# A change to a kernel

A Trainium2 kernel in Tile. Each change is traced through the code before it is run; then its result is given, and at the end why.

## The inputs

From the reference program:

~~~python
kernel_name = 'mk_cond_seq_d1_seqx_r2_a9e13e'
_drawn_inputs = setup_inputs
def setup_inputs(seed: int=0):
    np.random.seed(seed)
    _w = jnp.asarray
    def _rec_inputs():
        import jax
        import jax.numpy as jnp
        _rk = jax.random.key(seed)
        x = 7.22e-05 + 1 * jax.random.normal(jax.random.fold_in(_rk, 1), (2, 2048, 512), jnp.float32)
        _lenS = 2048 - jax.random.randint(jax.random.fold_in(_rk, 7), (2,), 0, max(1, 2048 // 4) + 1, jnp.int32)
        _lenS2 = 2048 - jax.random.randint(jax.random.fold_in(_rk, 8), (2,), 0, max(1, 2048 // 4) + 1, jnp.int32)
        cond_1024 = 0.0061147 + 1.02565 * jax.random.normal(jax.random.fold_in(_rk, 11), (2, 512), jnp.float32)
        return (x, cond_1024)
    x, cond_1024 = _rec_inputs()
    def _L0_cond_setup():
        import jax, jax.numpy as jnp
        import numpy as np
        DIM = 512
        FF_MULT = 2
        EPS = 1e-06
        def _ln(x):
            mu = jnp.mean(x, axis=-1, keepdims=True)
            var = jnp.mean(jnp.square(x - mu), axis=-1, keepdims=True)
            return (x - mu) * jax.lax.rsqrt(var + EPS)
        key = jax.random.key(seed)
        ks = jax.random.split(key, 12)
        b, n, d = (4, 1024, DIM)
        h = FF_MULT * d
        s = lambda fan_in: 1.0 / np.sqrt(fan_in)
        return {'x': jax.random.normal(ks[0], (b, n, d), jnp.float32), 't': jax.random.normal(ks[1], (b, d), jnp.float32), 'ada_w': jax.random.normal(ks[2], (d, 6 * d), jnp.float32) * s(d), 'ada_b': jnp.zeros((6 * d,), jnp.float32), 'ssm_w1': jax.random.normal(ks[3], (d, d), jnp.float32) * s(d), 'ssm_b1': jnp.zeros((d,), jnp.float32), 'ssm_w2': jax.random.normal(ks[4], (d, d), jnp.float32) * s(d), 'ssm_b2': jnp.zeros((d,), jnp.float32), 'ff_w1': jax.random.normal(ks[5], (d, h), jnp.float32) * s(d), 'ff_b1': jnp.zeros((h,), jnp.float32), 'ff_w2': jax.random.normal(ks[6], (h, d), jnp.float32) * s(h), 'ff_b2': jnp.zeros((d,), jnp.float32)}
    _L0_cond_all = _L0_cond_setup()
    _L0_cond_in = {k: v for k, v in _L0_cond_all.items() if k in ('ada_w', 'ada_b', 'ssm_w1', 'ssm_b1', 'ssm_w2', 'ssm_b2', 'ff_w1', 'ff_b1', 'ff_w2', 'ff_b2')}
    del _L0_cond_all
    return {'x': x, 'cond_1024': cond_1024, 'L0_cond_ada_w': _L0_cond_in['ada_w'], 'L0_cond_ada_b': _L0_cond_in['ada_b'], 'L0_cond_ssm_w1': _L0_cond_in['ssm_w1'], 'L0_cond_ssm_b1': _L0_cond_in['ssm_b1'], 'L0_cond_ssm_w2': _L0_cond_in['ssm_w2'], 'L0_cond_ssm_b2': _L0_cond_in['ssm_b2'], 'L0_cond_ff_w1': _L0_cond_in['ff_w1'], 'L0_cond_ff_b1': _L0_cond_in['ff_b1'], 'L0_cond_ff_w2': _L0_cond_in['ff_w2'], 'L0_cond_ff_b2': _L0_cond_in['ff_b2']}
def setup_inputs(seed=0):
    import zlib
    import numpy as np
    out = dict(_drawn_inputs(seed))
    spreads = {'L0_cond_ada_b': (0.0, 0.1),
     'L0_cond_ssm_b1': (0.0, 0.1),
     'L0_cond_ssm_b2': (0.0, 0.1),
     'L0_cond_ff_b1': (0.0, 0.1),
     'L0_cond_ff_b2': (0.0, 0.1)}
    factors = {}
    for name, (base, spread) in spreads.items():
        noise = np.random.default_rng([zlib.crc32(name.encode()), seed]).standard_normal(out[name].shape)
        drawn = base * np.exp(spread * noise) if base else spread * noise
        out[name] = jnp.asarray(drawn.astype(out[name].dtype))
    for name, factor in factors.items():
        out[name] = (out[name] * factor).astype(out[name].dtype)
    return out
~~~

## The kernel

This version passes the check below.

~~~python
from contextlib import ExitStack
import concourse.bass as bass
import concourse.tile as tile
from concourse import mybir
from concourse._compat import with_exitstack
from concourse.masks import make_identity
F32 = mybir.dt.float32
AF = mybir.ActivationFunctionType
ALU = mybir.AluOpType
EPS = 1e-06
HK_A = [
    (1, '-', 1, 0),
    (11, 'n', 10, 11),
    (3, '+', 3, 1),
    (27, '+', 11, 1),
    (26, '-', 27, 8),
    (25, '+', 13, 15),
    (25, '-', 25, 12),
    (24, '-', 27, 2),
    (23, '-', 3, 24),
    (8, '+', 8, 23),
    (8, '+', 0, 8),
    (22, '-', 12, 26),
    (21, 'n', 1, 22),
    (22, '+', 2, 22),
    (9, '-', 9, 11),
    (20, '-', 6, 27),
    (10, '+', 6, 10),
    (19, '-', 9, 10),
    (19, 'n', 26, 19),
    (0, '-', 4, 0),
    (23, '-', 23, 0),
    (4, '+', 4, 27),
    (27, '-', 6, 19),
    (2, '-', 27, 2),
    (5, '+', 5, 11),
    (5, '-', 5, 4),
    (27, '+', 19, 25),
    (27, '-', 27, 5),
    (18, '+', 15, 1),
    (14, '+', 14, 15),
    (15, '-', 21, 14),
    (6, '-', 6, 11),
    (14, '-', 14, 27),
    (7, 'n', 7, 6),
    (6, '+', 7, 27),
    (6, 'n', 23, 6),
    (13, '-', 13, 5),
]
HK_B = [
    (23, '-', 4, 6),
    (22, '-', 0, 23),
    (21, '+', 1, 3),
    (20, '-', 21, 22),
    (19, '-', 7, 21),
    (18, '-', 5, 21),
    (17, '+', 3, 23),
    (16, '-', 18, 23),
    (15, '-', 19, 16),
    (14, '-', 17, 15),
    (13, '-', 20, 14),
    (0, '+', 0, 16),
    (12, '-', 6, 21),
    (11, '+', 2, 23),
    (1, '+', 1, 12),
    (10, '-', 11, 20),
    (9, '-', 12, 10),
    (8, '-', 16, 9),
    (2, '-', 2, 3),
    (7, '-', 6, 7),
]
HK_P = [
    (5, True, 26, 20, ((5, -1), (7, 1))),
    (3, True, 25, 3, ((5, 1), (7, 1))),
    (0, True, 12, 22, ((6, 1),)),
    (2, True, 1, 13, ((1, -1), (7, -1))),
    (5, False, 8, 21, ((1, 1),)),
    (0, False, 21, 0, ((7, 1),)),
    (1, True, 3, 19, ((1, 1),)),
    (2, False, 20, 15, ((3, -1),)),
    (0, False, 22, 18, ((1, 1),)),
    (3, False, 19, 17, ((5, -1),)),
    (2, False, 10, 14, ((5, 1),)),
    (5, False, 23, 12, ((3, 1),)),
    (0, False, 24, 16, ((0, 1),)),
    (1, True, 11, 8, ((0, -1), (2, -1))),
    (5, False, 4, 10, ((2, 1),)),
    (0, False, 2, 23, ((4, -1), (5, -1))),
    (3, False, 27, 1, ((3, 1),)),
    (5, False, 0, 9, ((0, 1),)),
    (1, False, 9, 11, ((4, 1),)),
    (4, True, 18, 14, ()),
    (3, False, 5, 2, ((2, 1),)),
    (0, False, 6, 6, ((2, 1),)),
    (4, False, 15, 5, ((7, -1),)),
    (3, False, 14, 4, ()),
    (0, False, 7, 7, ((3, 1),)),
    (3, False, 13, 11, ((6, 1),)),
]
HK_BANK = {5: "y", 2: "x", 3: "v", 0: "x", 1: "y", 4: "v"}
@with_exitstack
def kernel_body(
    ctx: ExitStack,
    tc: tile.TileContext,
    x: bass.AP,
    cond: bass.AP,
    ada_w: bass.AP,
    ada_b: bass.AP,
    w1: bass.AP,
    b1: bass.AP,
    w2: bass.AP,
    b2: bass.AP,
    fw1: bass.AP,
    fb1: bass.AP,
    fw2: bass.AP,
    fb2: bass.AP,
    out: bass.AP,
):
    nc = tc.nc
    P = 128
    B, N, D = x.shape
    H = fw1.shape[1]
    KD = D // P
    KH = H // P
    C = 4
    TB = C * P
    HT = TB // 2
    NBLK = B * N // TB
    PER_B = N // TB
    NADA = ada_w.shape[1] // D
    const = ctx.enter_context(tc.tile_pool(name="const", bufs=1))
    big = ctx.enter_context(tc.tile_pool(name="big", bufs=8))
    sums = ctx.enter_context(tc.tile_pool(name="sums", bufs=4))
    work = ctx.enter_context(tc.tile_pool(name="work", bufs=1))
    small = ctx.enter_context(tc.tile_pool(name="small", bufs=3))
    ps_t = ctx.enter_context(tc.tile_pool(name="ps_t", bufs=2, space=bass.MemoryType.PSUM))
    ps_g = ctx.enter_context(tc.tile_pool(name="ps_g", bufs=2, space=bass.MemoryType.PSUM))
    ctx.enter_context(tc.manual_schedule())
    x_blk = x.flatten_outer_dims().rearrange("(i p c) d -> i p c d", p=P, c=C)
    out_blk = out.flatten_outer_dims().rearrange("(i p c) d -> i p c d", p=P, c=C)
    G = 32
    IDLE = 5
    R_COND, R_ADA = 0, B * KD
    R_B1 = R_ADA + NADA * KD
    R_FB1 = R_B1 + KD
    ROWS = R_FB1 + KH
    def big_tile(name):
        return big.tile([P, KD, D], F32, tag="big", name=name)
    xs = {}
    def load_x(i, pieces=1):
        xs[i] = big_tile(f"x_{i}")
        for s in range(pieces):
            c = slice(s * C // pieces, (s + 1) * C // pieces)
            nc.sync.dma_start(out=xs[i][:, c, :], in_=x_blk[i][:, c, :])
    ada = {}
    def load_ada(g):
        ada[g] = big_tile(f"ada_{g}")
        nc.sync.dma_start(
            out=ada[g], in_=ada_w[:, g * D : (g + 1) * D].rearrange("(k p) n -> p k n", p=P)
        )
    def load_w(name, w, t=None, eng=nc.sync):
        if t is None:
            t = const.tile([P, w.shape[0] // P, w.shape[1]], F32, tag=name, name=name)
        eng.dma_start(out=t, in_=w.rearrange("(k p) n -> p k n", p=P))
        return t
    def load_row(t, row):
        nc.sync.dma_start(out=t, in_=row.unsqueeze(0).to_broadcast([P, D]))
        return t
    brows = big_tile("brows")
    rows = brows[:ROWS, 2, :P]
    nc.scalar.dma_start(out=rows[R_COND:R_ADA, :], in_=cond.rearrange("b (k p) -> (b k) p", p=P))
    nc.scalar.dma_start(out=rows[R_ADA:R_B1, :], in_=ada_b.rearrange("(k p) -> k p", p=P))
    nc.scalar.dma_start(out=rows[R_B1:R_FB1, :], in_=b1.rearrange("(k p) -> k p", p=P))
    nc.scalar.dma_start(out=rows[R_FB1:ROWS, :], in_=fb1.rearrange("(k p) -> k p", p=P))
    ident = const.tile([P, P], F32, tag="ident", name="ident")
    make_identity(nc, ident)
    load_x(0, 2)
    load_ada(0)
    load_ada(1)
    w1_sb = load_w("w1", w1)
    load_ada(2)
    nc.gpsimd.memset(brows[:, :2, :], 0.0)
    for n, g in enumerate((2, 5)):
        nc.scalar.dma_start(
            out=brows[:B, n, :], in_=ada_b[g * D : (g + 1) * D].unsqueeze(0).to_broadcast([B, D])
        )
    w2_sb = load_w("w2", w2)
    b2_bc = work.tile([P, D], F32, tag="gb", name="gb2_0", bufs=2)
    load_row(b2_bc, b2)
    load_x(1)
    load_ada(3)
    load_ada(4)
    fw1_sb = load_w("fw1", fw1)
    mods = {}
    def modulation(g0, part):
        g = g0 + part
        pa = ps_g.tile([P, D], F32, tag="x", name=f"pada_{g}")
        w = ada[g].rearrange("p k (n m q) -> p k m n q", n=KD, q=G)
        for k in range(KD):
            for m in range(P // G):
                nc.tensor.matmul(
                    pa[m * G : (m + 1) * G, :P],
                    silu[:, k, :],
                    w[:, k, m],
                    start=(k == 0),
                    stop=(k == KD - 1),
                    tile_position=(0, m * G),
                    skip_group_check=True,
                )
        turned = pa[:, P : 2 * P]
        nc.vector.transpose(turned, pa[:, :P])
        turned = turned.rearrange("p (n q) -> p n q", n=KD)
        m = const.tile([P, KD, B], F32, tag=f"mod_{g0}_{part}", name=f"mod_{g0}_{part}")
        bias = colsT[:, R_ADA + g * KD : R_ADA + (g + 1) * KD]
        nc.vector.tensor_tensor(m, turned[:, :, :B], bias.unsqueeze(2).to_broadcast([P, KD, B]), ALU.add)
        mods[g0, part] = m
    gate, gate_rows = {}, {}
    def rows_of_gates(g):
        pa = ps_g.tile([P, D], F32, tag="x", name=f"pada_{g}")
        for k in range(KD):
            nc.tensor.matmul(
                pa[k * G : (k + 1) * G, :],
                silu[:, k, :],
                ada[g][:, k, :],
                start=True,
                stop=True,
                tile_position=(0, k * G),
            )
        r = work.tile([P, D], F32, tag="grows", name=f"grows_{g}", bufs=2)
        nc.vector.tensor_tensor(r, pa, brows[:, (2, 5).index(g), :], ALU.add)
        gate_rows[g] = r
    def make_gate(g, b):
        pg = ps_t.tile([P, D], F32, tag="t", name=f"pgate_{g}_{b}")
        nc.tensor.matmul(pg, pick_bc[:, b, :], gate_rows[g], start=True, stop=True)
        gate[g, b] = pg
    def quarters(lo, hi, a, b):
        return {"11": lo[:, :, a], "12": hi[:, :, a], "21": lo[:, :, b], "22": hi[:, :, b]}
    def sums_of_first(q, s, eng):
        return [
            lambda: eng.tensor_tensor(s[1], q["11"], q["21"], ALU.subtract),
            lambda: eng.tensor_tensor(q["21"], q["21"], q["22"], ALU.add),
            lambda: eng.tensor_tensor(s[0], q["21"], q["11"], ALU.subtract),
            lambda: eng.tensor_tensor(s[2], q["12"], s[0], ALU.subtract),
        ]
    def sums_of_second(q, s, eng, last=None):
        last = last or eng
        return [
            lambda: eng.tensor_tensor(s[1], q["22"], q["12"], ALU.subtract),
            lambda: eng.tensor_tensor(q["12"], q["12"], q["11"], ALU.subtract),
            lambda: eng.tensor_tensor(s[0], q["22"], q["12"], ALU.subtract),
            lambda: last.tensor_tensor(s[2], q["21"], s[0], ALU.subtract),
        ]
    def first_operands(q, s):
        return {"P1": q["11"], "P2": q["12"], "P3": s[2], "P4": q["22"], "P5": q["21"], "P6": s[0], "P7": s[1]}
    def second_operands(q, s):
        return {"P1": q["11"], "P2": q["21"], "P3": q["22"], "P4": s[2], "P5": q["12"], "P6": s[0], "P7": s[1]}
    def thirds(t):
        return [t[:, j] for j in range(3)]
    def weight_of_first(name, w_sb):
        K, M = w_sb.shape[1], w_sb.shape[2]
        tile_s = const.tile([P, 3, K // 2, M // 2], F32, tag=f"{name}_s", name=f"{name}_s")
        s = thirds(tile_s)
        lo, hi = w_sb[:, : K // 2, :], w_sb[:, K // 2 :, :]
        q = quarters(lo, hi, slice(0, M // 2), slice(M // 2, M))
        return first_operands(q, s), sums_of_first(q, s, nc.gpsimd), tile_s
    w2_s, fw2_s = [
        const.tile([P, 3, w.shape[0] // P // 2, D // 2], F32, tag=f"{n}_s", name=f"{n}_s")
        for n, w in (("w2", w2), ("fw2", fw2))
    ]
    def weight_of_second(w_sb, s, gt, engs):
        K = w_sb.shape[1]
        def fold(k):
            engs[k % len(engs)].tensor_tensor(w_sb[:, k, :], w_sb[:, k, :], gt, ALU.mult)
        ops = [lambda k=k: fold(k) for k in range(K)]
        lo, hi = w_sb[:, : K // 2, :], w_sb[:, K // 2 :, :]
        q = {
            "11": lo[:, :, : D // 2],
            "12": lo[:, :, D // 2 :],
            "21": hi[:, :, : D // 2],
            "22": hi[:, :, D // 2 :],
        }
        s = thirds(s)
        return second_operands(q, s), ops + sums_of_second(q, s, nc.gpsimd)
    Q = P // C
    ORDER = ("P1", "P2", "P6", "P5", "P7", "P3", "P4")
    BANK = {"P1": "y", "P6": "y", "P7": "y", "P4": "y", "P2": "x", "P5": "v", "P3": "v"}
    def group(name, kdim, lhs, rhs, after, hooks, parted=(), order=ORDER):
        ps = {}
        for p in order:
            b = BANK[p]
            fresh = b not in ps
            apart = p in parted
            if fresh:
                ps[b] = [
                    ps_g.tile([P, 2, HT], F32, tag=b, name=f"p{b}_{name}_{n}") for n in range(1 + apart)
                ]
            for j in range(2):
                for k in range(kdim):
                    nc.tensor.matmul(
                        ps[b][j * apart][:, j, :],
                        lhs(p, j, k),
                        rhs(p, j, k),
                        start=(fresh and j * (not apart) == 0 and k == 0),
                        stop=(p in ("P2", "P3", "P4") and k == kdim - 1),
                        skip_group_check=True,
                    )
                if apart:
                    after(p, {b: ps[b][j]}, slice(j, j + 1))
            if not apart:
                after(p, {b: ps[b][0]}, slice(0, 2))
            for op in hooks.get(p, ()):
                op()
    def hook(hooks, places, ops):
        for n, op in enumerate(ops):
            hooks.setdefault(places[min(n, len(places) - 1)], []).append(op)
    class Norm:
        def __init__(self, i, which):
            self.i, self.which, self.name = i, which, f"{which}_{i}"
            self.xn = {}
        def stats(self):
            n = self.name
            self.mv = small.tile([P, C, nc.vector.BN_AGGR_DIM], F32, tag="mv", name=f"mv{n}")
            def op(c):
                st = small.tile([P, nc.vector.BN_STATS_DIM], F32, tag="st", name=f"st{n}_{c}")
                nc.vector.bn_stats(st, xs[self.i][:, c, :])
                nc.vector.bn_aggr(self.mv[:, c, :], st)
            return [lambda c=c: op(c) for c in range(C)]
        def scales(self, on_dve=False):
            n, v = self.name, nc.gpsimd
            ve = small.tile([P, C], F32, tag="ve", name=f"ve{n}")
            v.tensor_scalar(ve, self.mv[:, :, 1], EPS, None, ALU.add)
            r = small.tile([P, C], F32, tag="r", name=f"r{n}")
            v.tensor_tensor(r, ve, minus_half, ALU.pow)
            e = small.tile([P, C], F32, tag="e", name=f"e{n}")
            self.rstd = small.tile([P, C], F32, tag="rstd", name=f"rstd{n}")
            self.nmr = small.tile([P, C], F32, tag="nmr", name=f"nmr{n}")
            if on_dve:
                v = nc.vector
                v.tensor_tensor(e, r, ve, ALU.mult)
                v.scalar_tensor_tensor(e, e, -0.5, r, ALU.mult, ALU.mult)
                v.scalar_tensor_tensor(self.rstd, e, 1.5, r, ALU.add, ALU.mult)
                v.scalar_tensor_tensor(self.nmr, self.mv[:, :, 0], -1.0, self.rstd, ALU.mult, ALU.mult)
                return
            v.tensor_tensor(e, r, r, ALU.mult)
            v.tensor_tensor(e, e, ve, ALU.mult)
            v.tensor_scalar(e, e, -0.5, 1.5, ALU.mult, ALU.add)
            v.tensor_tensor(self.rstd, r, e, ALU.mult)
            v.tensor_tensor(self.nmr, self.mv[:, :, 0], self.rstd, ALU.mult)
            v.tensor_scalar(self.nmr, self.nmr, -1.0, None, ALU.mult)
        def blocks(self):
            return work.tile([P, C, KD, C, Q], F32, tag="blocks", name=f"blocks{self.name}")
        def normal(self, c, eng=None, on_pe=False):
            if c == 0:
                self.nT = big_tile(f"nT{self.name}")
                self.xn = self.blocks().rearrange("p m k c q -> p m (k c q)") if on_pe else self.nT
            t = self.xn[:, c, :]
            x_c = xs[self.i][:, c, :]
            if eng is None:
                nc.scalar.activation(
                    t, x_c, AF.Identity, bias=self.nmr[:, c : c + 1], scale=self.rstd[:, c : c + 1]
                )
            else:
                eng.tensor_scalar(
                    t, x_c, self.rstd[:, c : c + 1], self.nmr[:, c : c + 1], ALU.mult, ALU.add
                )
        def turn(self, c):
            if c == 0:
                self.bl = self.blocks()
            nc.vector.transpose(
                self.bl[:, :, :, c, :].rearrange("p m k q -> p k m q"),
                self.nT[:, c, :].rearrange("p (k m q) -> p k m q", k=KD, m=C),
            )
        def move(self, engs=(nc.sync,), part=range(C)):
            for a in range(C):
                for m in part:
                    engs[m % len(engs)].dma_start(
                        out=self.nT[m * Q : (m + 1) * Q, a, :],
                        in_=self.bl[a * Q : (a + 1) * Q, m].rearrange("p k c q -> p (k c q)"),
                    )
        def transpose(self, k, pt=None):
            if pt is None:
                pt = ps_t.tile([P, TB], F32, tag="t", name=f"pt{self.name}_{k}")
            for c in range(C):
                nc.tensor.transpose(
                    pt[:, c * P : (c + 1) * P], self.xn[:, c, k * P : (k + 1) * P], ident
                )
            return pt
        def modulate(self, k, pt=None, eng=None):
            b = self.i // PER_B
            g0 = 0 if self.which == 1 else 3
            shift, scale = [mods[g0, part][:, k, b : b + 1] for part in range(2)]
            dst = self.nT.rearrange("p a (k c q) -> p a k c q", k=KD, c=C)[:, :, k]
            src = dst if pt is None else pt.rearrange("p (c a q) -> p a c q", c=C, a=C)
            if pt is None:
                dst = src = self.nT[:, :, k * P : (k + 1) * P]
            if eng is None:
                nc.scalar.activation(dst, src, AF.Identity, bias=shift, scale=scale)
            else:
                eng.tensor_scalar(dst, src, scale, shift, ALU.mult, ALU.add)
        def turned(self, on_dve=()):
            return [
                lambda k=k: self.modulate(k, self.transpose(k), nc.vector if k in on_dve else None)
                for k in range(KD)
            ]
        def moved(self, engs=(None,)):
            return [lambda k=k: self.modulate(k, eng=engs[k % len(engs)]) for k in range(KD)]
        def registers(self):
            h = self.nT.rearrange("p a (k h r) -> p a k h r", k=KD, h=2)
            return [h[:, :, k, col] for k in range(KD) for col in range(2)] + [
                forms[:, n] for n in range(16)
            ]
        def summed(self, eng, last=None):
            s = thirds(sums.tile([P, 3, C, KD // 2, HT // C], F32, tag="s", name=f"nS{self.name}"))
            h = self.nT.rearrange("p a (k h r) -> p a k h r", k=KD, h=2)
            lo, hi = h[:, :, : KD // 2], h[:, :, KD // 2 :]
            q = {
                "11": lo[:, :, :, 0],
                "12": lo[:, :, :, 1],
                "21": hi[:, :, :, 0],
                "22": hi[:, :, :, 1],
            }
            self.ops = second_operands(q, s)
            return sums_of_second(q, s, eng, last)
    def hidden(name, rhs, wops, bT, func, lo, hi, g, hooks, order=ORDER):
        m0 = 2 * g
        half = bT.shape[1] // 2
        def part(h, col):
            return h[:, m0 : m0 + 2, col * HT : (col + 1) * HT]
        s1, u2, s5 = part(lo, 0), part(lo, 1), part(hi, 1)
        def bias(r):
            cols = bT[:, r * half + m0 : r * half + m0 + 2]
            return cols.unsqueeze(2).to_broadcast([P, 2, HT])
        def after(p, ps, _):
            if p == "P1":
                nc.vector.tensor_tensor(s1, ps["y"], bias(0), ALU.add)
            elif p == "P2":
                nc.vector.tensor_tensor(s1, ps["x"], s1, ALU.add)
                nc.scalar.activation(s1, s1, func)
            elif p == "P6":
                nc.vector.tensor_tensor(u2, ps["y"], bias(0), ALU.add)
            elif p == "P5":
                nc.vector.tensor_tensor(s5, ps["v"], bias(1), ALU.add)
            elif p == "P7":
                nc.vector.tensor_tensor(s5, ps["y"], s5, ALU.add)
                nc.scalar.activation(s5, s5, func)
            elif p == "P3":
                nc.vector.tensor_tensor(u2, ps["v"], u2, ALU.add)
                nc.scalar.activation(u2, u2, func)
            else:
                for j in range(2):
                    nc.scalar.activation(
                        hi[:, m0 + j, :HT], ps["y"][:, j, :], func, bias=bT[:, half + m0 + j : half + m0 + j + 1]
                    )
        group(
            name,
            KD // 2,
            lambda p, j, k: wops[p][:, k, (m0 + j) * P : (m0 + j + 1) * P],
            lambda p, j, k: rhs[p][:, :, k, :].rearrange("p a (c q) -> p c a q", q=Q),
            after,
            hooks,
            order=order,
        )
    def residual(name, i, hops, wops, kdim, hooks, last=False, order=ORDER):
        xt = xs[i]
        F = D // 2
        q = {
            "11": xt[:, 0:2, :F],
            "12": xt[:, 0:2, F:],
            "21": xt[:, 2:4, :F],
            "22": xt[:, 2:4, F:],
        }
        dest = {"P1": "11", "P2": "11", "P6": "12", "P5": "22", "P7": "22", "P3": "12", "P4": "21"}
        def after(p, ps, js):
            d = q[dest[p]][:, js]
            nc.vector.tensor_tensor(d, ps[BANK[p]][:, js], d, ALU.add)
            if last and p in ("P7", "P4"):
                s = slice(2 + js.start, 2 + js.stop)
                f = slice(F, D) if p == "P7" else slice(0, F)
                nc.sync.dma_start(out=out_blk[i][:, s, f], in_=xt[:, s, f])
        parted = ("P1", "P6", "P7", "P4") if last else ()
        group(name, kdim, hops, lambda p, j, k: wops[p][:, k, :], after, hooks, parted, order)
    def biases(i, gb):
        return [
            lambda c=c: nc.gpsimd.tensor_tensor(xs[i][:, c, :], xs[i][:, c, :], gb, ALU.add)
            for c in range(C)
        ]
    def gate_bias(g, b, row, name):
        t = load_row(work.tile([P, D], F32, tag="gb", name=name, bufs=2), row)
        return t, lambda: nc.vector.tensor_tensor(t, gate[g, b], t, ALU.mult)
    def store(i, half):
        s = slice(half * C // 2, (half + 1) * C // 2)
        nc.sync.dma_start(out=out_blk[i][:, s, :], in_=xs[i][:, s, :])
    forms = const.tile([P, 16, C, HT // C], F32, tag="forms", name="forms")
    hA_0 = forms[:, :8].rearrange("p n a r -> p (n a r)").rearrange("p (k t) -> p k t", k=KD)
    def sums_of_registers(program, reg, engs):
        def op(n, d, f, a, b):
            eng = engs[n % len(engs)]
            if f == "n":
                nc.vector.scalar_tensor_tensor(reg[d], reg[a], -1.0, reg[b], ALU.mult, ALU.subtract)
            else:
                eng.tensor_tensor(reg[d], reg[a], reg[b], ALU.add if f == "+" else ALU.subtract)
        return [lambda z=(n,) + step: op(*z) for n, step in enumerate(program)]
    class First:
        def __init__(self, i, rhs, hooks, order=ORDER, hA=None):
            if hA is None:
                hA = big_tile(f"hA_{i}")
            self.i, self.lo, self.hi = i, hA[:, : KD // 2, :], hA[:, KD // 2 :, :]
            hidden(f"hA_{i}", rhs, w1_ops, b1T, AF.Gelu, self.lo, self.hi, 0, hooks, order)
        def summed(self, eng):
            s = thirds(sums.tile([P, 3, KD // 2, HT], F32, tag="s", name=f"hSA_{self.i}"))
            q = quarters(self.lo, self.hi, slice(0, HT), slice(HT, TB))
            self.ops = first_operands(q, s)
            return sums_of_first(q, s, eng)
        def __call__(self, p, j, k):
            return self.ops[p][:, k, j * P : (j + 1) * P]
    class Second:
        def __init__(self, i):
            self.i, self.lo, self.hi = i, big_tile(f"hClo_{i}"), big_tile(f"hChi_{i}")
            self.parts = {}
        def group(self, g, rhs, hooks):
            hidden(f"hC_{self.i}_{g}", rhs, fw1_ops, fb1T, AF.Gelu_apprx_tanh, self.lo, self.hi, g, hooks)
        def products(self, fa, fb, hooks):
            ends = {b: n for n, (b, *_) in enumerate(HK_P)}
            starts = [(n, b) for n, (b, fresh, *_) in enumerate(HK_P) if fresh]
            stops = set(ends.values())
            for n, b in starts:
                stops |= {max([m for m in range(n) if HK_P[m][0] == b], default=ends[b])}
            ps = {
                b: ps_g.tile([P, 2, HT], F32, tag=tag, name=f"p{tag}_hC_{self.i}_{b}")
                for b, tag in HK_BANK.items()
            }
            left = [sum(d == r for (*_, rs) in HK_P for r, _ in rs) for d in range(8)]
            fresh_dest, done = set(range(8)), []
            def dest(d):
                f, col = d // 2, d % 2
                h = (self.lo, self.hi)[f // 2]
                return h[:, 2 * (f % 2) : 2 * (f % 2) + 2, col * HT : (col + 1) * HT]
            def activate():
                for d in done:
                    for j in range(2):
                        h = dest(d)[:, j]
                        m = 2 * (d // 2) + j
                        nc.scalar.activation(h, h, AF.Gelu_apprx_tanh, bias=fb1T[:, m : m + 1])
                done.clear()
            for n, (b, fresh, ra, rb, reads) in enumerate(HK_P):
                for j in range(2):
                    nc.tensor.matmul(
                        ps[b][:, j, :],
                        fa[ra][:, j * P : (j + 1) * P],
                        fb[rb].rearrange("p a (c q) -> p c a q", q=Q),
                        start=(fresh and j == 0),
                        stop=(n in stops),
                        skip_group_check=True,
                    )
                for d, sign in reads:
                    if d not in fresh_dest:
                        op = ALU.add if sign > 0 else ALU.subtract
                        nc.vector.tensor_tensor(dest(d), dest(d), ps[b], op)
                for d, sign in reads:
                    if d in fresh_dest:
                        nc.scalar.activation(dest(d), ps[b], AF.Identity, scale=float(sign))
                        fresh_dest.discard(d)
                activate()
                for d, _ in reads:
                    left[d] -= 1
                    if not left[d]:
                        done.append(d)
                for op in hooks.get(n, ()):
                    op()
            activate()
        def summed(self, g, eng):
            s = thirds(sums.tile([P, 3, 2, HT], F32, tag="s", name=f"hSC_{self.i}_{g}"))
            r = slice(2 * g, 2 * g + 2)
            q = quarters(self.lo[:, r, :], self.hi[:, r, :], slice(0, HT), slice(HT, TB))
            self.parts[g] = first_operands(q, s)
            return sums_of_first(q, s, eng)
        def __call__(self, p, j, k):
            return self.parts[k // 2][p][:, k % 2, j * P : (j + 1) * P]
    def run(ops):
        for op in ops:
            op()
    EARLY, ALL = ("P1", "P2", "P6", "P5", "P7"), ORDER
    FIRST = ("P1", "P2", "P5", "P6", "P7", "P3", "P4")
    n1 = {0: Norm(0, 1), 1: Norm(1, 1)}
    minus_half = const.tile([P, C], F32, tag="minus_half", name="minus_half")
    nc.gpsimd.memset(minus_half, -0.5)
    silu = const.tile([P, KD, G], F32, tag="silu", name="silu")
    nc.gpsimd.memset(silu, 0.0)
    unread = small.tile([P, C], F32, tag="unread", name="unread", bufs=1)
    nc.scalar.activation(unread, minus_half, AF.Silu)
    colsT = const.tile([P, ROWS], F32, tag="colsT", name="colsT")
    pt = ps_t.tile([P, 512], F32, tag="t", name="rowsT")
    b1T = colsT[:, R_B1:R_FB1]
    fb1T = colsT[:, R_FB1:ROWS]
    idle = ps_g.tile([P, C, P], F32, tag="v", name="idle")
    for n in range(IDLE):
        if n == IDLE - 1:
            nc.tensor.transpose(pt[:, :ROWS], rows, ident[:ROWS, :ROWS])
        nc.tensor.matmul(
            idle, ident, ident.unsqueeze(1).to_broadcast([P, C, P]), start=True, stop=True
        )
    run(n1[0].stats())
    nc.vector.tensor_copy(colsT, pt[:, :ROWS])
    nc.scalar.activation(
        silu[:, :, :B].rearrange("p k b -> p b k"),
        colsT[:, R_COND:R_ADA].rearrange("p (b k) -> p b k", b=B),
        AF.Silu,
    )
    for g in (1, 4):
        rows_g = colsT[:, R_ADA + g * KD : R_ADA + (g + 1) * KD]
        nc.vector.tensor_scalar(rows_g, rows_g, 1.0, None, ALU.add)
    pick = const.tile([P, B], F32, tag="pick", name="pick")
    nc.vector.tensor_reduce(
        pick,
        ident.rearrange("p (k q) -> p q k", q=G)[:, :B, :],
        axis=mybir.AxisListType.X,
        op=ALU.add,
    )
    pick_bc = const.tile([P, B, P], F32, tag="pick_bc", name="pick_bc")
    nc.vector.tensor_copy(pick_bc, pick.unsqueeze(2).to_broadcast([P, B, P]))
    n1[0].scales(on_dve=True)
    w1_ops, w1_sums, _ = weight_of_first("w1", w1_sb)
    run(w1_sums)
    modulation(0, 0)
    for c in range(C):
        n1[0].normal(c, nc.vector if c % 2 else None, on_pe=True)
    modulation(0, 1)
    pts = {}
    def transposed(k):
        pts[k] = n1[0].transpose(k, ps_g.tile([P, TB], F32, tag="yv"[k % 2], name=f"pt1_0_{k}"))
    for k in range(KD):
        transposed(k)
    for k in range(KD):
        n1[0].modulate(k, pts[k], nc.vector if k % 2 else None)
    n1_sums = n1[0].summed(nc.vector)
    run(n1_sums[:2])
    load_ada(5)
    fw2_sb = load_w("fw2", fw2)
    gb, hA = {2: b2_bc}, {}
    found = {}
    def ssm_gate():
        make_gate(2, 0)
        found["w2"] = weight_of_second(w2_sb, w2_s, gate[2, 0], (nc.vector,))
    def gb2_0():
        nc.vector.tensor_tensor(b2_bc, gate[2, 0], b2_bc, ALU.mult)
    def fold2(lo, hi):
        return [lambda k=k: found["w2"][1][k]() for k in range(lo, hi)]
    hooks = {}
    hook(hooks, ("P1",), n1_sums[2:3])
    hook(hooks, ("P2",), [lambda: rows_of_gates(2)] + n1_sums[3:])
    st = n1[1].stats()
    hook(hooks, ("P5",), [ssm_gate, gb2_0] + biases(0, b2_bc) + fold2(0, 1))
    hook(hooks, ("P6",), fold2(1, 7))
    hook(hooks, ("P3", "P7"), st[:2])
    hook(hooks, ("P7",), [lambda: modulation(3, 0)])
    hA[0] = First(0, n1[0].ops, hooks, ("P1", "P2", "P5", "P6", "P3", "P7", "P4"), hA_0)
    w2_ops = found["w2"][0]
    hA_sums = hA[0].summed(nc.vector)
    run(hA_sums[:2])
    hooks = {}
    hook(hooks, ("P1",), hA_sums[2:3] + st[2:] + [n1[1].scales] + fold2(7, 8))
    hook(hooks, ("P2",), hA_sums[3:] + [lambda c=c: n1[1].normal(c, on_pe=True) for c in range(C)])
    hook(hooks, ("P6",), [lambda: modulation(3, 1)])
    hook(hooks, ("P7", "P3", "P4"), n1[1].turned())
    n2 = {0: Norm(0, 2)}
    st = n2[0].stats()
    hook(hooks, ("P3",), st[:2])
    fw1_ops, fw1_sums, fw1_s = weight_of_first("fw1", fw1_sb)
    hook(hooks, ("P2",), fw1_sums[:1])
    hook(hooks, ("P5",), fw1_sums[1:2])
    residual("oA_0", 0, hA[0], w2_ops, KD // 2, hooks, order=FIRST)
    n1_sums = n1[1].summed(nc.vector)
    run(st[2:3] + n1_sums[:2] + st[3:])
    hooks = {}
    hook(hooks, ("P1",), n1_sums[2:3] + [n2[0].scales])
    hook(hooks, ("P2",), n1_sums[3:] + [lambda c=c: n2[0].normal(c) for c in range(C)])
    hook(hooks, ("P2",), biases(1, gb[2]) + fw1_sums[2:])
    hook(hooks, ("P6",), [lambda: rows_of_gates(5)])
    hook(hooks, ("P6", "P6", "P7", "P7"), [lambda c=c: n2[0].turn(c) for c in range(C)])
    hook(hooks, ("P7",), [lambda: n2[0].move((nc.sync,), (0, 1))])
    fb2_bc = work.tile([P, D], F32, tag="gb", name="gb5_0", bufs=2)
    load_row(fb2_bc, fb2)
    load_x(2)
    gb[5] = fb2_bc
    hA[1] = First(1, n1[1].ops, hooks, FIRST)
    def ff_gate():
        make_gate(5, 0)
        found["fw2"] = weight_of_second(fw2_sb, fw2_s, gate[5, 0], (nc.vector,))
    def fold5(lo, hi):
        return [lambda k=k: found["fw2"][1][k]() for k in range(lo, hi)]
    def gb5_0():
        nc.vector.tensor_tensor(fb2_bc, gate[5, 0], fb2_bc, ALU.mult)
    n2[0].move((nc.scalar,), (2, 3))
    hA_sums = hA[1].summed(nc.vector)
    run(hA_sums[:2])
    n1[2] = Norm(2, 1)
    st = n1[2].stats()
    hooks = {}
    hook(hooks, ("P1",), hA_sums[2:3])
    hook(hooks, ("P2",), hA_sums[3:])
    hook(hooks, ("P2", "P5", "P5", "P6"), st)
    hook(hooks, ("P6",), [n1[2].scales])
    hook(hooks, ("P5",), n2[0].moved())
    hook(hooks, ("P6",), [ff_gate])
    hook(hooks, ("P7",), n2[0].summed(nc.gpsimd) + [lambda c=c: n1[2].normal(c) for c in range(C)])
    turns = [lambda c=c: n1[2].turn(c) for c in range(C)]
    residual("oA_1", 1, hA[1], w2_ops, KD // 2, hooks, order=FIRST)
    hC = Second(0)
    n2[1] = Norm(1, 2)
    hooks = {}
    hook(hooks, ("P1",), [gb5_0] + biases(0, gb[5]))
    hook(hooks, ("P1", "P1", "P2"), turns)
    hook(hooks, ("P2",), [n1[2].move])
    hook(hooks, ("P3", "P4"), fold5(0, 2))
    hC.group(0, n2[0].ops, hooks)
    hooks = {}
    hook(hooks, ("P1", "P1", "P2", "P6"), hC.summed(0, nc.gpsimd))
    hook(hooks, ("P2",), n1[2].moved())
    hook(hooks, ("P6",), n1[2].summed(nc.gpsimd))
    hook(hooks, ("P1", "P2", "P6", "P5"), n2[1].stats())
    hook(hooks, ("P5",), [n2[1].scales])
    hook(hooks, ("P1", "P2", "P6", "P5", "P7", "P3"), fold5(2, 8))
    hC.group(1, n2[0].ops, hooks)
    fw2_ops = found["fw2"][0]
    fa = [fw1_sb[:, k, f * 2 * P : (f + 1) * 2 * P] for f in range(4) for k in range(KD)] + [
        fw1_s[:, s, k, c * 2 * P : (c + 1) * 2 * P] for s in range(3) for k in range(2) for c in range(2)
    ]
    fb, fa_sums = {}, sums_of_registers(HK_A, fa, (nc.vector,))
    def take(n):
        ops = fa_sums[:n]
        del fa_sums[:n]
        return ops
    hooks = {}
    hook(hooks, ("P1",), [lambda: load_w("fw1", fw1, fw1_sb, nc.scalar)])
    hook(hooks, ("P1",), fold5(8, 12) + hC.summed(1, nc.gpsimd))
    hook(hooks, ("P2", "P6", "P6", "P5"), [lambda c=c: n2[1].normal(c) for c in range(C)])
    hook(hooks, ("P5", "P7", "P3", "P4"), [lambda c=c: n2[1].turn(c) for c in range(C)])
    hook(hooks, ("P4",), [lambda: n2[1].move((nc.sync, nc.scalar))])
    hook(hooks, ("P3", "P3", "P4", "P4"), take(4))
    hA[2] = First(2, n1[2].ops, hooks)
    n1[3] = Norm(3, 1)
    hooks = {}
    hook(hooks, ("P1",), [lambda: load_x(3)] + take(5))
    hook(hooks, ("P1",), n2[1].moved() + biases(2, gb[2]))
    fb[1] = n2[1].registers()
    hook(hooks, ("P2", "P6"), sums_of_registers(HK_B, fb[1], (nc.gpsimd,)))
    hook(hooks, ("P2",) * 6 + ("P6",) * 5 + ("P5",) * 6 + ("P7",) * 4 + ("P3",) * 3, take(24))
    hook(hooks, ("P5", "P7", "P3", "P4"), n1[3].stats())
    hook(hooks, ("P3",), [lambda: store(0, 0)])
    residual("oC_0", 0, hC, fw2_ops, KH // 2, hooks)
    store(0, 1)
    fold = None
    for i in range(1, NBLK):
        nxt, nx2, last = i + 1 < NBLK, i + 2 < NBLK, i + 1 == NBLK
        hC = Second(i)
        hooks = {}
        if i == 1:
            hook(hooks, range(0, 26), take(len(fa_sums)))
        if i == 1:
            hook(hooks, (0,), [n1[i + 2].scales])
        if nxt:
            hook(hooks, (1, 2, 3, 4), hA[i + 1].summed(nc.gpsimd))
        hook(hooks, (6, 7, 8, 9), biases(i, gb[5]))
        if nx2:
            hook(hooks, (12, 14, 16, 18), [lambda c=c: n1[i + 2].normal(c) for c in range(C)])
            hook(hooks, (14, 16, 18, 20), [lambda c=c: n1[i + 2].turn(c) for c in range(C)])
            hook(hooks, (20,), [n1[i + 2].move])
        if fold:
            hook(hooks, (2, 6, 23, 25), fold[:4])
        hook(hooks, (20,), hC.summed(0, nc.gpsimd))
        hC.products(fa, fb[i], hooks)
        hooks = {}
        hook(hooks, EARLY, hC.summed(1, nc.gpsimd if nxt else nc.vector))
        if nxt:
            if nx2:
                hook(hooks, ("P7",), n1[i + 2].moved())
            if fold:
                hook(hooks, EARLY, fold[4:8])
                hook(hooks, ("P7",), fold[8:])
            n2[i + 1] = Norm(i + 1, 2)
            hook(hooks, ("P3", "P4"), n2[i + 1].stats())
            residual(f"oA_{i + 1}", i + 1, hA[i + 1], w2_ops, KD // 2, hooks)
        else:
            for p in EARLY:
                run(hooks.get(p, ()))
        fold = None
        hooks = {}
        if i + 3 < NBLK:
            n1[i + 3] = Norm(i + 3, 1)
            hook(hooks, ("P1",), [lambda: load_x(i + 3)])
        if nxt:
            hook(hooks, ("P1",), [lambda: n2[i + 1].scales(on_dve=not nx2)])
            hook(hooks, ("P1",), [lambda c=c: n2[i + 1].normal(c) for c in range(C)])
            turns = ("P2", "P2", "P6") if nx2 else ("P1",)
            hook(hooks, turns, [lambda c=c: n2[i + 1].turn(c) for c in range(C)])
            hook(hooks, turns[-1:], [lambda: n2[i + 1].move((nc.sync, nc.scalar))])
        if i + 3 < NBLK:
            hook(hooks, ("P5", "P7", "P3", "P4"), n1[i + 3].stats())
            hook(hooks, ("P4",), [n1[i + 3].scales])
        refold2 = (i + 2) % PER_B == 0 and nx2
        if refold2:
            b = (i + 2) // PER_B
            gb[2], multiply_2 = gate_bias(2, b, b2, f"gb2_{b}")
            hook(hooks, ("P1",), [lambda: load_w("w2", w2, w2_sb)])
        if nx2:
            if refold2:
                hook(hooks, ("P1",), [lambda: make_gate(2, b)])
                hook(hooks, ("P6",), [multiply_2])
            hook(hooks, ("P1", "P2"), n1[i + 2].summed(nc.gpsimd))
            hook(hooks, ("P6",) if refold2 else ("P2", "P6"), biases(i + 2, gb[2]))
        if nxt:
            moved = n2[i + 1].moved((None,) if nx2 else (None, nc.vector))
            hook(hooks, ("P7",) if nx2 else ("P5", "P7", "P5", "P7"), moved)
        hook(hooks, ("P3",), [lambda: store(i, 0)])
        refold5 = (i + 1) % PER_B == 0 and nxt
        if refold5:
            b = (i + 1) // PER_B
            gb[5], multiply_5 = gate_bias(5, b, fb2, f"gb5_{b}")
        if nxt:
            late = {}
            def form(eng):
                fb[i + 1] = n2[i + 1].registers()
                return sums_of_registers(HK_B, fb[i + 1], (eng,))
            if not nx2:
                hook(hooks, ("P7",) * 9 + ("P3",) * 6 + ("P4",), [lambda n=n: late_form(n) for n in range(len(HK_B))])
                def late_form(n):
                    if n == 0:
                        late["ops"] = form(nc.vector)
                    late["ops"][n]()
        residual(f"oC_{i}", i, hC, fw2_ops, KH // 2, hooks, last)
        if not last:
            store(i, 1)
        if nx2:
            run(form(nc.gpsimd))
        if refold5:
            load_w("fw2", fw2, fw2_sb)
            make_gate(5, b)
            fw2_ops, fold = weight_of_second(fw2_sb, fw2_s, gate[5, b], (nc.vector,))
        hooks = {}
        if refold5:
            hook(hooks, ("P6",), [multiply_5])
        if refold2:
            w2_ops, w2_fold = weight_of_second(w2_sb, w2_s, gate[2, b], (nc.vector,))
            hook(hooks, ALL, w2_fold)
        if nx2:
            hA[i + 2] = First(i + 2, n1[i + 2].ops, hooks)
_INS = [
    "x",
    "cond_1024",
    "L0_cond_ada_w",
    "L0_cond_ada_b",
    "L0_cond_ssm_w1",
    "L0_cond_ssm_b1",
    "L0_cond_ssm_w2",
    "L0_cond_ssm_b2",
    "L0_cond_ff_w1",
    "L0_cond_ff_b1",
    "L0_cond_ff_w2",
    "L0_cond_ff_b2",
]
_OUTS = [((2, 2048, 512), "float32")]
def kernel(**inputs):
    import numpy as _np
    import concourse.bacc as _bacc
    import concourse.tile as _tile
    from concourse import mybir as _mybir
    from concourse.bass_utils import run_bass_kernel_spmd as _run
    nc = _bacc.Bacc("TRN2", target_bir_lowering=False, num_devices=1)
    arrays, args = {}, []
    for name in _INS:
        a = _np.ascontiguousarray(inputs[name])
        arrays[f"in_{name}_dram"] = a
        args.append(
            nc.dram_tensor(
                f"in_{name}_dram", a.shape, _mybir.dt.from_np(a.dtype), kind="ExternalInput"
            ).ap()
        )
    for i, (shape, dtype) in enumerate(_OUTS):
        dt = _mybir.dt.from_np(_np.dtype(dtype))
        args.append(nc.dram_tensor(f"out_{i}_dram", shape, dt, kind="ExternalOutput").ap())
    with _tile.TileContext(nc) as tc:
        kernel_body(tc, *args)
    r = _run(nc, [arrays], core_ids=[0])
    got = tuple(r.results[0][f"out_{i}_dram"] for i in range(len(_OUTS)))
    return got[0]
~~~

## The check

Each version is built for the chip and then run in the instruction-level simulator with its race detector on. The run must end, and the outputs must be finite and agree with the reference within bounds. A version can fail by a data race, a semaphore race, a deadlock, NaN or inf, wrong values, a read of memory that it has not written, or a refusal by the build. The simulator fills memory that was never written with NaN and refuses most reads of bytes that still belong to an earlier tile. Tile gives a tile its slot at its first write; tiles of one tag take their slots in the order in which the code first writes them, while other ready work may be reordered; a deadlock over slots is found when the kernel is built. The race detector takes semaphore waits and drains, with what follows from them, as order. Queue order serves between TensorE's matmuls and transposes, except in the row-tile case below; on another engine it does not order a compute instruction's write after an earlier compute instruction's read, whatever the distance. It also counts as data races, when nothing orders them, two engines on one PSUM bank and 32-partition quadrant, reads included; two matmuls from different row tiles of one tiling mode into one bank and quadrant; and two Pool instructions in which different Q7 cores both read or both write the same 16 partitions, the cores being counted from each operand's start partition. A wait on an engine's compute instruction covers its earlier compute instructions. Most reads of SBUF or PSUM bytes last written under another tensor's name are refused, padding included.

## Change 1, to the kernel above

~~~diff
--- before.py
+++ after.py
@@ -519,7 +519,7 @@
             self.parts = {}
         def group(self, g, rhs, hooks):
             hidden(f"hC_{self.i}_{g}", rhs, fw1_ops, fb1T, AF.Gelu_apprx_tanh, self.lo, self.hi, g, hooks)
-        def products(self, fa, fb, hooks):
+        def products(self, fa, fb, hooks, last=False):
             ends = {b: n for n, (b, *_) in enumerate(HK_P)}
             starts = [(n, b) for n, (b, fresh, *_) in enumerate(HK_P) if fresh]
             stops = set(ends.values())
@@ -552,14 +552,16 @@
                         stop=(n in stops),
                         skip_group_check=True,
                     )
-                for d, sign in reads:
-                    if d not in fresh_dest:
-                        op = ALU.add if sign > 0 else ALU.subtract
-                        nc.vector.tensor_tensor(dest(d), dest(d), ps[b], op)
-                for d, sign in reads:
-                    if d in fresh_dest:
-                        nc.scalar.activation(dest(d), ps[b], AF.Identity, scale=float(sign))
-                        fresh_dest.discard(d)
+                fresh_reads = [r for r in reads if r[0] in fresh_dest]
+                other_reads = [r for r in reads if r not in fresh_reads]
+                fresh_dest -= {d for d, _ in fresh_reads}
+                for turn in (fresh_reads, other_reads)[:: 1 if last else -1]:
+                    for d, sign in turn:
+                        if turn is fresh_reads:
+                            nc.scalar.activation(dest(d), ps[b], AF.Identity, scale=float(sign))
+                        else:
+                            op = ALU.add if sign > 0 else ALU.subtract
+                            nc.vector.tensor_tensor(dest(d), dest(d), ps[b], op)
                 activate()
                 for d, _ in reads:
                     left[d] -= 1
@@ -704,7 +706,7 @@
     hook(hooks, ("P6",), [ff_gate])
     hook(hooks, ("P7",), n2[0].summed(nc.gpsimd) + [lambda c=c: n1[2].normal(c) for c in range(C)])
     turns = [lambda c=c: n1[2].turn(c) for c in range(C)]
-    residual("oA_1", 1, hA[1], w2_ops, KD // 2, hooks, order=FIRST)
+    residual("oA_1", 1, hA[1], w2_ops, KD // 2, hooks)
     hC = Second(0)
     n2[1] = Norm(1, 2)
     hooks = {}
@@ -768,7 +770,7 @@
         if fold:
             hook(hooks, (2, 6, 23, 25), fold[:4])
         hook(hooks, (20,), hC.summed(0, nc.gpsimd))
-        hC.products(fa, fb[i], hooks)
+        hC.products(fa, fb[i], hooks, last)
         hooks = {}
         hook(hooks, EARLY, hC.summed(1, nc.gpsimd if nxt else nc.vector))
         if nxt:
~~~

### Trace

1. The diff, hunk by hunk.
 - Hunk 1: `products` takes a new keyword `last=False`. No buffer.
 - Hunk 2: the two loops over `reads` become two lists, `fresh_reads` and `other_reads`, walked in one of two orders. Touches PSUM tiles `ps[b]` (tags x, y, v), the `hClo`/`hChi` slices from `dest(d)`, and the set `fresh_dest`.
 - Hunk 3: `residual("oA_1", ...)` loses `order=FIRST` and takes the default `ORDER`. Touches PSUM tags y, x, v of that group, the tile `xs[1]`, and the moment at which each hook list of the group runs.
 - Hunk 4: the call becomes `hC.products(fa, fb[i], hooks, last)`.

2. Hunks 1 and 4. `last` is set at the head of each trip by `nxt, nx2, last = i + 1 < NBLK, i + 2 < NBLK, i + 1 == NBLK`. With B*N = 4096 and TB = 512, NBLK is 8, so i runs 1 to 7 and `last` is true only at i = 7. The name exists before the call. Closed.

3. Hunk 2, Python side. `fresh_dest -= {...}` works in place on a set local to `products`; `dest` and `activate` do not read it. Do the two lists partition `reads`? No `HK_P` entry names one d twice, and `r not in fresh_reads` compares pairs, so yes. For `()` (n = 19) both lists are empty and nothing is issued. `turn is fresh_reads` compares identity, and two empty lists are still distinct objects. Closed.

4. Hunk 2, trips with `last` false. The slice `[::-1]` gives `other_reads` then `fresh_reads`, the earlier order. At n = 0, reads ((5,-1),(7,1)) are both fresh, giving two ScalarE activations. At n = 1, ((5,1),(7,1)) are both other, giving two VectorE ops. Middle, n = 15: ((4,-1),(5,-1)); destination 4 has its first read at n = 8? Looking there, n = 8 reads ((1,1),), and 4 first appears at n = 15, so 4 is fresh and 5 is other. VectorE goes first on 5, then ScalarE on 4, as before.

5. Hunk 2, i = 7. At n = 15 ScalarE copies `ps[0]` into `dest(4)`, then VectorE subtracts it from `dest(5)`. The destinations differ (`col` 0 and 1), so the values do not depend on the order. Both engines read one PSUM tile; the skill's PSUM page says ScalarE and VectorE reads on one bank and quadrant collide, but these are accesses to one tile whose dependences Tile serializes per bank in whichever order they are issued. Later adds to `dest(4)` (n = 18) come after its fresh write. `left` and `done` are still updated after both turns. Closed.

6. Hunk 3, the accumulation. `FIRST` is P1, P2, P5, P6, P7, P3, P4; `ORDER` is P1, P2, P6, P5, P7, P3, P4. Only P5 and P6 swap. Bank y holds P1, P6, P7, P4 in that order either way; v holds P5, P3; x holds P2. `fresh` is true at P1, P2 and P5 in both orders, so the start flags fall on the same products. Bank y at P6 is P1+P6, added to `"12"`; v at P5 goes to `"22"`. Values unchanged. Closed.

7. Hunk 3, operands. P6 now comes earlier, and reads `s[0]` of hA_1's sums and of `w2_s`. `s[0]` of hA_1 is `hA_sums[2]`, hooked on P1, before P6. The sum in `w2_s` was formed by `fold2` during block 0. P5 reads `q["21"]`, already altered by `hA_sums[1]` before the group. Closed.

8. Hunk 3, the hooks. `group` runs `for op in hooks.get(p, ())` after each product, so the P6 list now runs before the P5 list. The lists are built by:
 - `hook(hooks, ("P2", "P5", "P5", "P6"), st)`: st[0] on P2, st[1] and st[2] on P5, st[3] on P6.
 - `hook(hooks, ("P6",), [n1[2].scales])` and `[ff_gate]` on P6.
 - `n2[0].moved()` on P5.
 
 Emission now is: P1: hA_sums[2]; P2: hA_sums[3], st[0]; P6: st[3], scales, ff_gate; P5: st[1], st[2], moved; P7: summed, normal.

9. Does `scales` still read only what has been written? Each stats op c ends with `nc.vector.bn_aggr(self.mv[:, c, :], st)`, which writes column c of the tile `mv1_2`. `scales` begins with `v.tensor_scalar(ve, self.mv[:, :, 1], EPS, None, ALU.add)` on GpSimd, over all C = 4 columns. When this is issued only c = 0 and c = 3 have been written; c = 1 and c = 2 are issued later, after P5. Under `FIRST` the order was st[1], st[2], then st[3], scales, so all four were there.

10. Could the scheduler move st[1] and st[2] ahead of `scales`? In traced order the read precedes those writes, so the dependence between them is a write after a read, which holds the writes back. Nothing else writes columns 1 and 2 of `mv1_2`: the tile is made in `stats()` by `small.tile(..., tag="mv")` and only the four `bn_aggr` calls write it.

11. What do those bytes hold? Tag `mv` has bufs = 3; tiles are first written in the order mv1_0, mv1_1, mv2_0, mv1_2. The fourth takes over a slot of an earlier one, so columns 1 and 2 hold bytes last written under an earlier tile's name. The check refuses such a read; were the bytes untouched they would be unwritten. Either way the read is refused at `ve`, before `r` and `rstd` become values for n1[2].

12. Remaining places. `ff_gate` on P6 needs `gate_rows[5]`, written by `rows_of_gates(5)` in hA_1's P6 hook, earlier. `n2[0].moved()` on P5 still precedes `n2[0].summed` and `normal` on P7. The `ps_t` tile of `make_gate(5, 0)` finds gate[2,0] already past its last reads (`fold2(7, 8)` and `gb2_0`). No cycle over slots appears from the swap.

13. Weighing. The `products` rewrite keeps values and orderings. The swap of P5 and P6 in `oA_1` puts `n1[2].scales` ahead of two of the four statistics it reads, on every schedule, and nothing wrote those bytes under that tile's name. The forecast is a refused read at the first GpSimd instruction of `scales` for block 2, ahead of any wrong value at the output.

Verdict before the run: it reads memory that it has not written, or goes out of bounds (chance of passing: 3 in 100).

### Result

The version read memory that it had not written, or went out of bounds.

~~~text
RuntimeError: Attempt to read data for sbuf tensor mv1_2_574 (id: 81) accessed memory that's potentially conflicting with
  - mv1_0_132 (line 322, id: 26)
~~~

## Trying a fix

Steps 9 to 11 found it: the refused tensor `mv1_2_574` (id 81) still holds bytes of `mv1_0_132` (line 322, id 26). All four statistics must precede `n1[2].scales`; moving the two on P5 to P6 does this and keeps the new product order.

~~~diff
--- before.py
+++ after.py
@@ -701,5 +701,5 @@
     hook(hooks, ("P1",), hA_sums[2:3])
     hook(hooks, ("P2",), hA_sums[3:])
-    hook(hooks, ("P2", "P5", "P5", "P6"), st)
+    hook(hooks, ("P2", "P6", "P6", "P6"), st)
     hook(hooks, ("P6",), [n1[2].scales])
     hook(hooks, ("P5",), n2[0].moved())
~~~

The P6 list now runs st[1], st[2], st[3], then `n1[2].scales` and `ff_gate`, so every column of `mv1_2` is written before its read. `n2[0].moved()` stays on P5, before its sums on P7. No tile is added, and the tiles of each tag but `st` keep their order of first writes. What remains is a hidden fault in the reordered reads of `products` at i = 7, which looks unlikely because Tile orders those accesses. Chance of passing: 94 in 100.

The patched version passed the check.

The run confirms that the fault is gone: all four statistics now come before `scales`, and no second fault shows in the check. The patched version was not run on a chip. The patch cures the fault. It gives up only the spread of st[1] and st[2] over another product's hooks. The new `ORDER` and the `products` rewrite both stay, neither tested alone.

## Why change 1 failed

The deciding rule is the check's: most reads of bytes last written under another tile's name are refused, and this one is. It applies here because `group` runs a product's hooks right after that product, so the order of the products is also the order of the hook lists. Before the change, `order=FIRST` protected these lines by putting the P5 list ahead of the P6 list.

By the code, a chip would be harmed too: chunks 1 and 2 of block 2 would be normalised with leftover statistics (not run on a chip).

The trace in hindsight. The forecast before the run of change 1 was right. Step 9 decided it, by listing which `bn_aggr` calls precede `scales`; step 11 gave the slot reuse.

Step 12 is false in "gate[2,0] already past its last reads (`fold2(7, 8)` and `gb2_0`)". `fold2(7, 8)` runs op 7, the `s[2]` sum, which does not read the gate. The folds that read the gate are ops 0 to 3, so the last of them lie in `fold2(1, 7)` on P6 of `hA_0`. The conclusion there is unaffected. Step 3 is incomplete in "For `()` (n = 19)": the entry at n = 23 reads `()` too, with the same outcome. Step 13 is false in "The `products` rewrite keeps values and orderings": the values stay, but at i = 7 the ScalarE and VectorE reads of one bank change places at n = 3, 13 and 15, the entries with both fresh and other reads. Step 5 treats only n = 15; at n = 3 and n = 13 the destinations differ too, so its conclusion holds there.

The result agrees with step 10: the late statistics were not moved ahead of `scales`. The patched version keeps the `products` rewrite and the swap of P5 and P6, and passed with both, in keeping with steps 3 to 7.

To carry over. When the order of a group's products changes, re-list the hooks in the new order and check that every column a hook reads, such as the four of `mv`, is written earlier in the new order.
